# A change to a kernel

A Trainium2 kernel in Tile for eight cores. Each change is traced through the code before it is run; then its result is given, and at the end why.

## The inputs

From the reference program:

~~~python
kernel_name = 'mk_prb_d1_jaxref_r4_c44b06'
~~~

The reference program's inputs, by name, type and shape, before any split over the cores:

~~~text
L0_attn_x: bfloat16 [2, 2048, 256]
L0_attn_W_Q: bfloat16 [16, 64, 256]
L0_attn_b_Q: bfloat16 [16, 64]
L0_attn_W_K: bfloat16 [16, 64, 256]
L0_attn_b_K: bfloat16 [16, 64]
L0_attn_W_V: bfloat16 [16, 64, 256]
L0_attn_b_V: bfloat16 [16, 64]
L0_attn_W_O: bfloat16 [16, 256, 64]
L0_attn_b_O: bfloat16 [256]
L0_ffn_router_weight: bfloat16 [32, 256]
L0_ffn_e_score_correction_bias: bfloat16 [32]
L0_ffn_gate_up_proj: bfloat16 [32, 256, 256]
L0_ffn_down_proj: bfloat16 [32, 256, 128]
L0_ffn_shared_gate: bfloat16 [512, 256]
L0_ffn_shared_up: bfloat16 [512, 256]
L0_ffn_shared_down: bfloat16 [256, 512]
~~~

## The kernel

This version passes the check below.

~~~python
import numpy as np
import ml_dtypes
import concourse.bass as bass
import concourse.tile as tile
from concourse import mybir
from concourse.kernels.custom_comms.mesh import (
    tile_mesh_allgather_device,
    tile_mesh_alltoall_device,
    tile_mesh_reducescatter_device,
)
BF = mybir.dt.bfloat16
F32 = mybir.dt.float32
I32 = mybir.dt.int32
ALU = mybir.AluOpType
ACTF = mybir.ActivationFunctionType
AX = mybir.AxisListType
GROUPS = [list(range(8))]
ROW = 288
ONES2 = float(np.array([0x3F803F80], np.uint32).view(np.float32)[0])
def input_shard_spec():
    heads = ("core_a", "core_b")
    every = ("core_a", "core_b", "hbm")
    return {
        "L0_attn_W_Q": (heads, None, None),
        "L0_attn_W_K": (heads, None, None),
        "L0_attn_W_V": (heads, None, None),
        "L0_attn_b_Q": (heads, None),
        "L0_attn_b_K": (heads, None),
        "L0_ffn_gate_up_proj": (every, None, None),
        "L0_ffn_down_proj": (every, None, None),
    }
def _consts():
    bf = ml_dtypes.bfloat16
    p = np.arange(128)
    ident = np.eye(128)
    same = (p[:, None] // 64) == (p[None, :] // 64)
    tri = (same & (p[:, None] <= p[None, :])).astype(np.float32)
    e = p // 32
    pre = ((e[:, None] == e[None, :]) & (p[:, None] < p[None, :])).astype(np.float32)
    alle = (e[:, None] == e[None, :]).astype(np.float32)
    cbf = np.stack([ident, tri, pre, alle], axis=1).astype(bf)
    j = (p % 32) // 8
    r = p % 8
    base = r * 8 + j * 2
    cf = np.zeros((128, 28), np.float32)
    cf[:, 0] = base
    cf[:, 1] = base + 1
    cf[:, 2] = 4096 + p
    cf[:, 4:20] = (np.arange(16)[None, :] % 4) * 128 + p[:, None]
    for k in range(4):
        cf[:, 20 + k] = e == k
        cf[:, 24 + k] = -1.0 * (e == k)
    return cbf, cf
def kernel(tc: tile.TileContext, ins: dict, outs: list) -> None:
    nc = tc.nc
    out = outs[0]
    x = ins["L0_attn_x"]
    cbf_np, cf_np = _consts()
    cbf_d = nc.inline_tensor(cbf_np, name="cbf_const")
    cf_d = nc.inline_tensor(cf_np, name="cf_const")
    tab_mine = nc.dram_tensor("tab_mine", [512, ROW], BF)
    tab_all = nc.dram_tensor("tab_all", [4096, ROW], BF)
    part_d = nc.dram_tensor("part_d", [4096 + 128, 256], BF)
    rout_d = nc.dram_tensor("rout_d", [512, 256], BF)
    from contextlib import ExitStack
    ctx = ExitStack()
    sb = ctx.enter_context(tc.sbuf_pool(name="sb", bufs=1))
    wk = ctx.enter_context(tc.sbuf_pool(name="wk", bufs=2))
    pp = ctx.enter_context(tc.psum_pool(name="pp", bufs=1))
    ET = mybir.EngineType
    def ps_s():
        return pp.tile([128, 512], F32, name="ps_s", tag="s", bufs=5)
    def ps_r(dt=F32, n=512):
        return pp.tile([128, n], dt, name="ps_r", tag="r", bufs=3)
    ps_st = ps_mi = ps_r
    with ctx, nc.allow_non_contiguous_dma(reason="small loads"), tc.manual_schedule(
        engines={ET.PE, ET.Activation, ET.DVE, ET.Pool, ET.SP}
    ):
        def load_T(eng, name, src, rows, cols):
            t = sb.tile([128, cols // 128, rows], BF, name=name)
            eng.dma_start_transpose(out=t[:], in_=src)
            return t
        pid = nc.sync.partition_id()
        xf = x.rearrange("b t d -> (b t) d")
        xt = []
        for c in range(4):
            t = sb.tile([128, 4, 256], BF, name=f"xt{c}")
            nc.sync.dma_start(
                out=t[:],
                in_=xf[bass.ds(pid % 2 * 2048 + c * 512, 512), :].rearrange("(t p) d -> p t d", p=128),
            )
            xt.append(t)
        wkT = load_T(nc.scalar, "wkT", ins["L0_attn_W_K"].rearrange("h k d -> (h k) d"), 256, 256)
        wqT = load_T(nc.scalar, "wqT", ins["L0_attn_W_Q"].rearrange("h k d -> (h k) d"), 256, 256)
        wvT = load_T(nc.scalar, "wvT", ins["L0_attn_W_V"].rearrange("h k d -> (h k) d"), 256, 256)
        cb = sb.tile([128, 4, 128], BF, name="cb")
        nc.gpsimd.dma_start(out=cb[:], in_=cbf_d[:, :, :])
        ident, tri, pre_m, alle = cb[:, 0, :], cb[:, 1, :], cb[:, 2, :], cb[:, 3, :]
        bqk = sb.tile([128, 4], BF, name="bqk")
        nc.gpsimd.dma_start(out=bqk[:, 2:4], in_=ins["L0_attn_b_K"].rearrange("(a h) k -> (h k) a", a=2))
        nc.gpsimd.dma_start(out=bqk[:, 0:2], in_=ins["L0_attn_b_Q"].rearrange("(a h) k -> (h k) a", a=2))
        pidg = nc.gpsimd.partition_id()
        xo = sb.tile([128, 4, 256], BF, name="xo")
        for b in range(2):
            nc.sync.dma_start(
                out=xo[b * 64:(b + 1) * 64, :, :],
                in_=x[b, :, :].rearrange("(j r p) d -> r p j d", r=8, p=64)[bass.ds(pid, 1), :, :, :].rearrange("r p j d -> (r p) j d"),
            )
        cf = sb.tile([128, 28], F32, name="cf")
        nc.sync.dma_start(out=cf[:], in_=cf_d[:, :])
        eb = sb.tile([128, 32], BF, name="eb")
        nc.sync.dma_start(out=eb[:], in_=ins["L0_ffn_e_score_correction_bias"][:].unsqueeze(0).broadcast_to([128, 32]))
        rwT = load_T(nc.sync, "rwT", ins["L0_ffn_router_weight"][:, :], 32, 256)
        wo_n = sb.tile([128, 2, 16, 64], BF, name="wo_n")
        for dt_ in range(2):
            nc.sync.dma_start(
                out=wo_n[:, dt_, :, :],
                in_=ins["L0_attn_W_O"][:, dt_ * 128:(dt_ + 1) * 128, :].rearrange("h d k -> d h k"),
            )
        sgT = load_T(nc.sync, "sgT", ins["L0_ffn_shared_gate"][:, :], 512, 256)
        suT = load_T(nc.sync, "suT", ins["L0_ffn_shared_up"][:, :], 512, 256)
        sdT = load_T(nc.sync, "sdT", ins["L0_ffn_shared_down"][:, :], 256, 512)
        guT = load_T(nc.sync, "guT", ins["L0_ffn_gate_up_proj"].rearrange("e o h -> (e o) h"), 1024, 256)
        dnT = load_T(nc.sync, "dnT", ins["L0_ffn_down_proj"].rearrange("e h i -> (e h) i"), 1024, 128)
        woT = sb.tile([128, 8, 256], BF, name="woT")
        for dt_ in range(2):
            nc.sync.dma_start_transpose(
                out=woT[:, :, dt_ * 128:(dt_ + 1) * 128],
                in_=wo_n[:, dt_, :, :].rearrange("p h k -> p (h k)"),
            )
        bv = sb.tile([128, 8], BF, name="bv")
        nc.sync.dma_start(out=bv[:], in_=ins["L0_attn_b_V"].rearrange("(a h) k -> (h k) a", a=8))
        bo = sb.tile([128, 256], BF, name="bo")
        nc.sync.dma_start(out=bo[:], in_=ins["L0_attn_b_O"][:].unsqueeze(0).broadcast_to([128, 256]))
        wz = sb.tile([128, 512], BF, name="wz")
        nc.gpsimd.memset(wz[:], 0.0)
        def warm_pe(n, w=512):
            for _ in range(n):
                for k in range(2):
                    ps = ps_s()
                    nc.tensor.matmul(out=ps[:, 0:w], lhsT=wz[:, 0:128], rhs=wz[:, 0:w], start=True, stop=True)
        warm_pe(10)
        QA = [sb.tile([128, 2048], BF, name=f"QA{h}") for h in range(4)]
        KA = [sb.tile([128, 2048], BF, name=f"KA{h}") for h in range(4)]
        V = sb.tile([128, 16, 4, 65], BF, name="V")
        for h in range(4):
            lo = (1 - h % 2) * 64
            nc.vector.memset(QA[h][lo:lo + 64, :].bitcast(F32), 0.0)
            nc.gpsimd.memset(KA[h][lo:lo + 64, :].bitcast(F32), ONES2)
        mcols = [sb.tile([128, 128], BF, name=f"mcol{k}") for k in range(6)]
        for t in mcols:
            nc.gpsimd.memset(t[:], 0.0)
        nc.gpsimd.memset(V[:, :, :, 64:65], 1.0)
        zt = sb.tile([128, 256], BF, name="zt")
        nc.gpsimd.memset(zt[:], 0.0)
        nc.sync.dma_start(
            out=part_d[:, :].rearrange("(n p) c -> p n c", p=128),
            in_=zt[:].unsqueeze(1).broadcast_to([128, 33, 256]),
        )
        iota5 = sb.tile([128, 512], F32, name="iota5")
        nc.gpsimd.iota(iota5[:], [[1, 512]], base=0, channel_multiplier=0, allow_small_or_imprecise_dtypes=True)
        warm = sb.tile([128, 1], F32, name="warm")
        nc.vector.memset(warm[:], 1.0)
        eps = sb.tile([128, 1], F32, name="eps")
        nc.vector.memset(eps[:], 1e-5)
        nc.scalar.activation(out=warm[:], in_=warm[:], func=ACTF.Sqrt)
        bqf = sb.tile([128, 4], F32, name="bqf")
        bq8 = sb.tile([128, 2], F32, name="bq8")
        nc.gpsimd.tensor_copy(out=bqf[:], in_=bqk[:])
        nc.gpsimd.tensor_scalar(out=bq8[:], in0=bqf[:, 0:2], scalar1=0.125, scalar2=None, op0=ALU.mult)
        def ln_stats(src, nm):
            st = wk.tile([128, 4, 6], F32, name=f"st_{nm}", tag="lnst")
            mv = sb.tile([128, 4, 2], F32, name=f"mv_{nm}")
            for i in range(4):
                nc.vector.bn_stats(out=st[:, i, :], in_=src[:, i, :])
            for i in range(4):
                nc.vector.bn_aggr(out=mv[:, i, :], in_=st[:, i, :])
            rs = sb.tile([128, 4], F32, name=f"rs_{nm}")
            nc.scalar.activation(out=rs[:], in_=mv[:, :, 1], func=ACTF.Sqrt, bias=eps[:, 0:1])
            return mv, rs
        xnT = [sb.tile([128, 2, 512], BF, name=f"xnT{c}") for c in range(4)]
        def ln_chunk(c, mv, rs):
            nc.vector.reciprocal(out=rs[:], in_=rs[:])
            xn = wk.tile([128, 4, 256], BF, name="xn")
            for i in (3, 0, 1, 2):
                (nc.gpsimd if i == 3 else nc.vector).tensor_scalar(
                    out=xn[:, i, :], in0=xt[c][:, i, :], scalar1=mv[:, i, 0:1], scalar2=rs[:, i:i + 1],
                    op0=ALU.subtract, op1=ALU.mult,
                )
            pt = ps_st(BF, 1024)
            for dt_ in range(2):
                for i in range(4):
                    nc.tensor.transpose(
                        out=pt[:, dt_ * 512 + i * 128: dt_ * 512 + (i + 1) * 128],
                        in_=xn[:, i, dt_ * 128:(dt_ + 1) * 128], identity=ident,
                    )
            return pt
        def kq_mm(ps, wT, c, pr):
            for dt_ in range(2):
                nc.tensor.matmul(
                    out=ps, lhsT=wT[:, dt_, pr * 128:(pr + 1) * 128], rhs=xnT[c][:, dt_, :],
                    start=dt_ == 0, stop=dt_ == 1,
                )
        def k_evac(ps, c, pr, split=False):
            for par in range(2):
                rows = slice(par * 64, par * 64 + 64)
                if split and par:
                    nc.vector.tensor_scalar(
                        out=KA[2 * pr + par][rows, c * 512:(c + 1) * 512], in0=ps[rows],
                        scalar1=bqf[rows, 2 + pr:3 + pr], scalar2=None, op0=ALU.add,
                    )
                    continue
                nc.scalar.activation(
                    out=KA[2 * pr + par][rows, c * 512:(c + 1) * 512], in_=ps[rows], func=ACTF.Identity,
                    bias=bqf[rows, 2 + pr:3 + pr], scale=1.0,
                )
        def q_evac(ps, c, pr, split=False):
            for par in range(2):
                rows = slice(par * 64, par * 64 + 64)
                if split and par:
                    nc.vector.tensor_scalar(
                        out=QA[2 * pr + par][rows, c * 512:(c + 1) * 512], in0=ps[rows],
                        scalar1=0.125, scalar2=bq8[rows, pr:pr + 1], op0=ALU.mult, op1=ALU.add,
                    )
                    continue
                nc.scalar.activation(
                    out=QA[2 * pr + par][rows, c * 512:(c + 1) * 512], in_=ps[rows], func=ACTF.Identity,
                    bias=bq8[rows, pr:pr + 1], scale=0.125,
                )
        def k_pair(c, pr):
            ps = ps_mi()
            kq_mm(ps[:], wkT, c, pr)
            k_evac(ps[:], c, pr, True)
        def q_pair(c, pr):
            ps = ps_mi()
            kq_mm(ps[:], wqT, c, pr)
            q_evac(ps[:], c, pr, True)
        def v_half(c, hf, ps):
            for k in range(2):
                i = hf * 2 + k
                for dt_ in range(2):
                    nc.tensor.matmul(
                        out=ps[:, k * 256:(k + 1) * 256], lhsT=xnT[c][:, dt_, i * 128:(i + 1) * 128],
                        rhs=wvT[:, dt_, :], start=dt_ == 0, stop=dt_ == 1,
                    )
            nc.scalar.activation(
                out=V[:, c * 4 + hf * 2:c * 4 + hf * 2 + 2, :, 0:64],
                in_=ps.rearrange("p (t h k) -> p t h k", t=2, h=4), func=ACTF.Copy,
            )
        stages = [(c, pr) for c in range(4) for pr in range(2)]
        items = [(s, qt) for s in range(8) for qt in range(4)]
        NI = len(items)
        mxs = {}
        def unit(t, kc):
            s, qt = items[t]
            c, pr = stages[s]
            q0 = c * 512 + qt * 128
            if kc == 0:
                mxs[t] = wk.tile([128, 2, 4], F32, name="mx", bufs=6)
            ps = [ps_s(), ps_s()]
            for k in range(2):
                h = 2 * pr + (1 - k)
                rows = slice((1 - k) * 64, (1 - k) * 64 + 64)
                nc.tensor.matmul(
                    out=ps[k][:], lhsT=QA[h][rows, q0:q0 + 128], rhs=KA[h][rows, kc * 512:(kc + 1) * 512],
                    start=True, stop=True,
                )
            for k in range(2):
                nc.vector.tensor_reduce(out=mxs[t][:, k, kc:kc + 1], in_=ps[k][:], axis=AX.X, op=ALU.max)
        def fin_max(t):
            s, qt = items[t]
            c, pr = stages[s]
            q0 = c * 512 + qt * 128
            mc = mcols[t % 6]
            nc.vector.tensor_reduce(
                out=mc[:].rearrange("p (a b) -> p a b", a=2)[:, :, 0], in_=mxs[t][:], axis=AX.X, op=ALU.max, negate=True)
            if t < 2:
                return
            nc.sync.dma_start(out=QA[2 * pr][64:65, q0:q0 + 128], in_=mc[:, 64:65])
            nc.sync.dma_start(out=QA[2 * pr + 1][0:1, q0:q0 + 128], in_=mc[:, 0:1])
        def fin_pe(t):
            if t >= 2:
                return
            s, qt = items[t]
            c, pr = stages[s]
            q0 = c * 512 + qt * 128
            pt = ps_mi(BF, 128)
            nc.tensor.transpose(out=pt[:], in_=mcols[t % 6][:], identity=ident)
            nc.scalar.activation(out=QA[2 * pr][64:65, q0:q0 + 128], in_=pt[64:65, :], func=ACTF.Copy)
            nc.scalar.activation(out=QA[2 * pr + 1][0:1, q0:q0 + 128], in_=pt[0:1, :], func=ACTF.Copy)
        sts = {}
        avs = {}
        pts = {}
        Ons = {}
        def st_step(g):
            t, k = divmod(g, 8)
            s, qt = items[t]
            c, pr = stages[s]
            h = 2 * pr + k // 4
            q0 = c * 512 + qt * 128
            ps = ps_st()
            for m in range(4):
                kt = (k % 4) * 4 + m
                nc.tensor.matmul(
                    out=ps[:, m * 128:(m + 1) * 128], lhsT=KA[h][:, kt * 128:(kt + 1) * 128],
                    rhs=QA[h][:, q0:q0 + 128], start=True, stop=True,
                )
            pt = wk.tile([128, 512], BF, name="pt", bufs=12)
            nc.scalar.activation(out=pt[:], in_=ps[:], func=ACTF.Exp)
            pts[g] = pt
        def av_burst(j, steps=range(4)):
            t, par = divmod(j, 2)
            s, qt = items[t]
            c, pr = stages[s]
            h = 2 * pr + par
            if steps[0] == 0:
                avs[j] = ps_r(F32, 65)
            av = avs[j]
            for i in steps:
                pt = pts.pop(4 * j + i)
                for m in range(4):
                    kt = i * 4 + m
                    nc.tensor.matmul(
                        out=av[:], lhsT=pt[:, m * 128:(m + 1) * 128], rhs=V[:, kt, h, :],
                        start=kt == 0, stop=kt == 15,
                    )
            if steps[-1] == 3:
                av_fin(t, par, avs.pop(j))
        a2a_src = [sb.tile([128, 8, 64], BF, name=f"a2s{s}") for s in range(8)]
        a2a_dst = [sb.tile([128, 8, 64], BF, name=f"a2d{s}") for s in range(8)]
        avcs = {}
        def av_fin(t, par, av):
            s, qt = items[t]
            if par == 0:
                avcs[t] = wk.tile([128, 2, 65], F32, name="avc")
            avc = avcs[t]
            nc.scalar.activation(out=avc[:, par, :], in_=av[:], func=ACTF.Copy)
            if par == 0:
                return
            rl = wk.tile([128, 2], F32, name="rl")
            nc.vector.reciprocal(out=rl[:], in_=avc[:, :, 64])
            if qt == 0:
                Ons[s] = wk.tile([128, 4, 2, 64], BF, name="On")
            nc.gpsimd.tensor_tensor(
                out=Ons[s][:, qt, :, :], in0=avc[:, :, 0:64],
                in1=rl[:].unsqueeze(2).broadcast_to([128, 2, 64]), op=ALU.mult,
            )
        def a2a(s):
            pt = ps_mi(BF, 512)
            On = Ons.pop(s)
            for qt in range(4):
                nc.tensor.transpose(
                    out=pt[:, qt * 128:(qt + 1) * 128], in_=On[:, qt, :, :].rearrange("p a b -> p (a b)"), identity=ident)
            nc.scalar.activation(out=a2a_src[s][:].rearrange("p r t -> p (r t)"), in_=pt[:], func=ACTF.Copy)
            tile_mesh_alltoall_device(tc, a2a_dst[s][:], a2a_src[s][:], replica_groups=GROUPS)
        sh = {}
        xnf = wk.tile([128, 4, 256], F32, name="xnf", tag="ev")
        tab = sb.tile([128, 4, ROW], BF, name="tab")
        xlo = sb.tile([128, 4, 256], BF, name="xlo")
        xoT = sb.tile([128, 2, 512], BF, name="xoT")
        xlT = sb.tile([128, 2, 512], BF, name="xlT")
        mr = sb.tile([128, 8, 16], BF, name="mr")
        pre = sb.tile([128, 4, 256], F32, name="pre")
        def own_ln():
            mv, rs = stat
            nc.vector.reciprocal(out=rs[:], in_=rs[:])
            for i in range(4):
                nc.gpsimd.tensor_scalar(
                    out=xnf[:, i, :], in0=xo[:, i, :], scalar1=mv[:, i, 0:1], scalar2=rs[:, i:i + 1],
                    op0=ALU.subtract, op1=ALU.mult,
                )
            nc.gpsimd.tensor_copy(out=tab[:, :, 0:256], in_=xnf[:])
            nc.gpsimd.tensor_tensor(out=xlo[:], in0=xnf[:], in1=tab[:, :, 0:256], op=ALU.subtract)
        def own_T(src, dst):
            pt = ps_mi(BF, 1024)
            for dt_ in range(2):
                for i in range(4):
                    nc.tensor.transpose(
                        out=pt[:, dt_ * 512 + i * 128: dt_ * 512 + (i + 1) * 128],
                        in_=src[:, i, dt_ * 128:(dt_ + 1) * 128], identity=ident,
                    )
            nc.scalar.activation(out=dst[:, 0, :], in_=pt[:, 0:512], func=ACTF.Copy)
            nc.vector.tensor_copy(out=dst[:, 1, :], in_=pt[:, 512:1024])
        def router():
            plg = ps_mi(F32, 128)
            for i in range(4):
                n = 0
                for src in (xoT, xlT):
                    for dt_ in range(2):
                        nc.tensor.matmul(
                            out=plg[:, i * 32:(i + 1) * 32], lhsT=src[:, dt_, i * 128:(i + 1) * 128],
                            rhs=rwT[:, dt_, :], start=n == 0, stop=n == 3,
                        )
                        n += 1
            sc = sb.tile([128, 4, 32], F32, name="sc")
            nc.scalar.activation(out=sc[:].rearrange("p a b -> p (a b)"), in_=plg[:], func=ACTF.Tanh, scale=0.5)
            nc.gpsimd.tensor_scalar(out=sc[:], in0=sc[:], scalar1=0.5, scalar2=0.5, op0=ALU.mult, op1=ALU.add)
            scb = sb.tile([128, 4, 32], F32, name="scb")
            nc.gpsimd.tensor_tensor(out=scb[:], in0=sc[:], in1=eb[:].unsqueeze(1).broadcast_to([128, 4, 32]), op=ALU.add)
            mx8 = sb.tile([128, 4, 8], F32, name="mx8")
            for i in range(4):
                nc.vector.max(out=mx8[:, i, :], in_=scb[:, i, :])
            msk = sb.tile([128, 4, 32], F32, name="msk")
            for i in range(4):
                nc.gpsimd.tensor_scalar(out=msk[:, i, :], in0=scb[:, i, :], scalar1=mx8[:, i, 7:8], scalar2=None, op0=ALU.is_ge)
            mk = sb.tile([128, 8, 4, 4], BF, name="mk")
            nc.gpsimd.tensor_copy(out=mk[:], in_=msk[:].rearrange("p j (s e) -> p s j e", s=8))
            wt = sb.tile([128, 4, 32], F32, name="wt")
            nc.gpsimd.tensor_tensor(out=wt[:], in0=sc[:], in1=msk[:], op=ALU.mult)
            sh["wt"] = wt
            tile_mesh_alltoall_device(tc, mr[:], mk[:].rearrange("p s j e -> p s (j e)"), replica_groups=GROUPS)
        def router2():
            wt = sh.pop("wt")
            wsum = sb.tile([128, 4], F32, name="wsum")
            nc.vector.tensor_reduce(out=wsum[:], in_=wt[:], axis=AX.X, op=ALU.add)
            nc.vector.tensor_scalar(out=wsum[:], in0=wsum[:], scalar1=1e-20, scalar2=0.4, op0=ALU.add, op1=ALU.mult)
            nc.vector.reciprocal(out=wsum[:], in_=wsum[:])
            nc.gpsimd.tensor_tensor(out=tab[:, :, 256:288], in0=wt[:], in1=wsum[:].unsqueeze(2).broadcast_to([128, 4, 32]), op=ALU.mult)
            nc.gpsimd.dma_start(out=tab_mine[:, :].rearrange("(j p) f -> p j f", p=128), in_=tab[:])
            tile_mesh_allgather_device(tc, tab_all[:, :], tab_mine[:, :], replica_groups=GROUPS)
        hs = sb.tile([128, 4, 512], BF, name="hs")
        xb = sb.tile([128, 4, 256], F32, name="xb")
        def sh_bias():
            bvb = sb.tile([128, 8, 128], BF, name="bvb")
            nc.gpsimd.tensor_copy(out=bvb[:], in_=bv[:].unsqueeze(2).broadcast_to([128, 8, 128]))
            sh["bvb"] = bvb
        def sh_bias2():
            bias_o = sb.tile([128, 256], F32, name="bias_o")
            bvb = sh.pop("bvb")
            ps = ps_mi(F32, 256)
            for k in range(8):
                nc.tensor.matmul(out=ps[:], lhsT=bvb[:, k, :], rhs=woT[:, k, :], start=k == 0, stop=k == 7)
            nc.vector.tensor_tensor(out=bias_o[:], in0=ps[:], in1=bo[:], op=ALU.add)
            nc.gpsimd.tensor_tensor(out=xb[:], in0=xo[:], in1=bias_o[:].unsqueeze(1).broadcast_to([128, 4, 256]), op=ALU.add)
        def sh_gate(si):
            pg = ps_mi()
            for dt_ in range(2):
                nc.tensor.matmul(out=pg[:], lhsT=sgT[:, dt_, si * 128:(si + 1) * 128], rhs=xoT[:, dt_, :], start=dt_ == 0, stop=dt_ == 1)
            th = wk.tile([128, 512], BF, name="th2")
            nc.scalar.activation(out=th[:], in_=pg[:], func=ACTF.Tanh, scale=0.5)
            a = wk.tile([128, 512], BF, name="sa", tag="eg2")
            nc.vector.tensor_scalar(out=a[:], in0=pg[:], scalar1=0.5, scalar2=None, op0=ALU.mult)
            nc.gpsimd.tensor_tensor(out=th[:], in0=th[:], in1=a[:], op=ALU.mult)
            nc.gpsimd.tensor_tensor(out=a[:], in0=th[:], in1=a[:], op=ALU.add)
            sh[si] = a
        def sh_up(si):
            pu = ps_mi()
            for dt_ in range(2):
                nc.tensor.matmul(out=pu[:], lhsT=suT[:, dt_, si * 128:(si + 1) * 128], rhs=xoT[:, dt_, :], start=dt_ == 0, stop=dt_ == 1)
            u = wk.tile([128, 512], BF, name="eu")
            nc.scalar.activation(out=u[:], in_=pu[:], func=ACTF.Copy)
            nc.gpsimd.tensor_tensor(out=hs[:, si, :], in0=sh.pop(si)[:], in1=u[:], op=ALU.mult)
        def sh_down(i2):
            py = ps_mi()
            for k in range(2):
                i = i2 * 2 + k
                for si in range(4):
                    nc.tensor.matmul(out=py[:, k * 256:(k + 1) * 256], lhsT=hs[:, si, i * 128:(i + 1) * 128], rhs=sdT[:, si, :], start=si == 0, stop=si == 3)
            nc.vector.tensor_tensor(
                out=pre[:, i2 * 2:i2 * 2 + 2, :].rearrange("p a b -> p (a b)"), in0=py[:],
                in1=xb[:, i2 * 2:i2 * 2 + 2, :].rearrange("p a b -> p (a b)"), op=ALU.add)
        idx_g = sb.tile([128, 16], I32, name="idx_g")
        idx_s = sb.tile([128, 16], I32, name="idx_s")
        ext = sb.tile([128, 2, 68], BF, name="ext")
        cnt = sb.tile([128, 2], BF, name="cnt")
        lsb = sb.tile([128, 128], BF, name="lsb")
        ge = sb.tile([128, 2, 2, 512], BF, name="ge")
        exm = sb.tile([128, 2, 4, 2, 68], BF, name="exm")
        r16 = sb.tile([128, 16, 68], F32, name="r16")
        def pos1():
            mperm = sb.tile([128, 4, 4, 8], BF, name="mperm")
            nc.vector.tensor_copy(out=mperm[:], in_=mr[:].rearrange("p r (j e) -> p e j r", e=4))
            pl = ps_mi(F32, 128)
            nc.tensor.matmul(out=pl[:], lhsT=tri, rhs=mperm[:].rearrange("p e j r -> p (e j r)"), start=True, stop=True)
            nc.vector.tensor_copy(out=lsb[:], in_=pl[:])
        def pos2():
            plt = ps_mi(BF, 128)
            nc.tensor.transpose(out=plt[:], in_=lsb[:], identity=ident)
            nc.vector.tensor_copy(out=ext[:, :, 0:64], in_=plt[:].rearrange("p (b t) -> p b t", b=2))
            nc.vector.tensor_copy(out=cnt[:], in_=ext[:, :, 63])
        def pos3():
            pT = ps_mi(F32, 4)
            nc.tensor.matmul(out=pT[:, 0:2], lhsT=pre_m, rhs=cnt[:], start=True, stop=True)
            nc.tensor.matmul(out=pT[:, 2:3], lhsT=alle, rhs=cnt[:, 0:1], start=True, stop=True)
            ts = sb.tile([128, 4], F32, name="ts")
            nc.vector.tensor_copy(out=ts[:, 0:3], in_=pT[:, 0:3])
            nc.vector.tensor_tensor(out=ts[:, 1:2], in0=ts[:, 1:2], in1=ts[:, 2:3], op=ALU.add)
            te = sb.tile([128, 2], F32, name="te")
            nc.vector.tensor_tensor(out=te[:], in0=ts[:, 0:2], in1=cnt[:], op=ALU.add)
            tse = sb.tile([128, 2, 2], F32, name="tse")
            nc.vector.tensor_scalar(out=tse[:, 0, :], in0=ts[:, 0:2], scalar1=512.0, scalar2=None, op0=ALU.min)
            nc.vector.tensor_scalar(out=tse[:, 1, :], in0=te[:], scalar1=512.0, scalar2=None, op0=ALU.min)
            nc.vector.tensor_copy(out=ext[:, :, 64], in_=tse[:, 0, :])
            nc.vector.tensor_tensor(out=ext[:, :, 65], in0=tse[:, 0, :], in1=ext[:, :, 64], op=ALU.subtract)
            nc.vector.tensor_copy(out=ext[:, :, 66], in_=cf[:, 0:2])
            nc.vector.memset(ext[:, :, 67:68], 1.0)
            for a in range(2):
                for b in range(2):
                    nc.gpsimd.tensor_scalar(out=ge[:, a, b, :], in0=iota5[:], scalar1=tse[:, a, b:b + 1], scalar2=None, op0=ALU.is_ge)
        def pos4():
            for a in range(2):
                nc.gpsimd.tensor_tensor(
                    out=exm[:, a, :, :, :].rearrange("p e b f -> p e (b f)"),
                    in0=ext[:].rearrange("p b f -> p (b f)").unsqueeze(1).broadcast_to([128, 4, 136]),
                    in1=cf[:, 20 + 4 * a:24 + 4 * a].unsqueeze(2).broadcast_to([128, 4, 136]), op=ALU.mult)
        def pos5(e):
            pr = ps_mi(F32, 272)
            for k in range(4):
                n = 0
                for a in range(2):
                    for b in range(2):
                        nc.tensor.matmul(
                            out=pr[:, k * 68:(k + 1) * 68], lhsT=ge[:, a, b, k * 128:(k + 1) * 128], rhs=exm[:, a, e, b, :],
                            start=n == 0, stop=n == 3,
                        )
                        n += 1
            nc.scalar.activation(out=r16[:, e * 4:(e + 1) * 4, :].rearrange("p a b -> p (a b)"), in_=pr[:], func=ACTF.Copy)
        def pos6():
            cl = sb.tile([128, 16], F32, name="cl")
            nc.vector.tensor_tensor(out=cl[:], in0=cf[:, 4:20], in1=r16[:, :, 64], op=ALU.subtract)
            nc.vector.tensor_tensor(out=cl[:], in0=cl[:], in1=r16[:, :, 65], op=ALU.subtract)
            cmp = sb.tile([128, 16, 64], BF, name="cmp")
            nc.vector.tensor_tensor(out=cmp[:], in0=r16[:, :, 0:64], in1=cl[:].unsqueeze(2).broadcast_to([128, 16, 64]), op=ALU.is_le)
            tok = sb.tile([128, 16], F32, name="tok")
            nc.vector.tensor_reduce(out=tok[:], in_=cmp[:], axis=AX.X, op=ALU.add)
            nc.vector.scalar_tensor_tensor(out=tok[:], in0=r16[:, :, 66], scalar=64.0, in1=tok[:], op0=ALU.mult, op1=ALU.add)
            nc.vector.tensor_tensor(out=tok[:], in0=tok[:], in1=r16[:, :, 67], op=ALU.mult)
            nc.vector.tensor_copy(out=idx_g[:], in_=tok[:])
            inv = sb.tile([128, 16], F32, name="inv")
            nc.vector.tensor_scalar(out=inv[:], in0=r16[:, :, 67], scalar1=-1.0, scalar2=1.0, op0=ALU.mult, op1=ALU.add)
            nc.vector.scalar_tensor_tensor(out=tok[:], in0=inv[:], scalar=cf[:, 2:3], in1=tok[:], op0=ALU.mult, op1=ALU.add)
            nc.vector.tensor_copy(out=idx_s[:], in_=tok[:])
        xes, wss, egs, eus = {}, {}, {}, {}
        def ex_gather(e):
            xe = wk.tile([128, 4, ROW], BF, name="xe")
            for k in range(4):
                ct = e * 4 + k
                nc.gpsimd.indirect_dma_start(
                    out=xe[:, k, :], out_offset=None, in_=tab_all[:, :],
                    in_offset=bass.IndirectOffsetOnAxis(ap=idx_g[:, ct:ct + 1].bitcast(mybir.dt.uint32), axis=0),
                )
            xes[e] = xe
        def ex_T(e):
            xe = xes[e]
            ws = wk.tile([128, 4], F32, name="ws")
            nc.gpsimd.tensor_scalar(
                out=ws[:].unsqueeze(2), in0=xe[:, :, bass.ds(256 + pidg * 4 + e, 1)], scalar1=0.5, scalar2=None, op0=ALU.mult,
            )
            wss[e] = ws
            xeT = wk.tile([128, 2, 512], BF, name="xeT")
            pt = ps_mi(BF, 1024)
            for dt_ in range(2):
                for k in range(4):
                    nc.tensor.transpose(
                        out=pt[:, dt_ * 512 + k * 128: dt_ * 512 + (k + 1) * 128],
                        in_=xe[:, k, dt_ * 128:(dt_ + 1) * 128], identity=ident,
                    )
            nc.scalar.activation(out=xeT[:, 0, :], in_=pt[:, 0:512], func=ACTF.Copy)
            nc.vector.tensor_copy(out=xeT[:, 1, :], in_=pt[:, 512:1024])
            xes[e] = xeT
        def ex_gate(e):
            xeT = xes[e]
            pg = ps_mi()
            for dt_ in range(2):
                nc.tensor.matmul(out=pg[:], lhsT=guT[:, dt_, e * 256:e * 256 + 128], rhs=xeT[:, dt_, :], start=dt_ == 0, stop=dt_ == 1)
            g = wk.tile([128, 512], BF, name="eg2")
            nc.vector.tensor_scalar(out=g[:], in0=pg[:], scalar1=7.0, scalar2=None, op0=ALU.min)
            th = wk.tile([128, 512], BF, name="th2")
            nc.scalar.activation(out=th[:], in_=g[:], func=ACTF.Tanh, scale=0.5)
            egs[e] = (g, th)
        def ex_up(e):
            xeT = xes.pop(e)
            pu = ps_mi()
            for dt_ in range(2):
                nc.tensor.matmul(out=pu[:], lhsT=guT[:, dt_, e * 256 + 128:e * 256 + 256], rhs=xeT[:, dt_, :], start=dt_ == 0, stop=dt_ == 1)
            u = wk.tile([128, 512], BF, name="eu")
            nc.vector.tensor_scalar(out=u[:], in0=pu[:], scalar1=7.0, scalar2=-7.0, op0=ALU.min, op1=ALU.max)
            g, th = egs.pop(e)
            nc.vector.scalar_tensor_tensor(out=g[:], in0=th[:], scalar=1.0, in1=g[:], op0=ALU.add, op1=ALU.mult)
            hh = wk.tile([128, 512], BF, name="hh")
            nc.gpsimd.tensor_tensor(out=hh[:], in0=u[:], in1=g[:], op=ALU.mult)
            eus[e] = hh
        def ex_down(e, k2):
            hh = eus[e]
            py = ps_mi()
            for k in range(2):
                kk = k2 * 2 + k
                nc.tensor.matmul(out=py[:, k * 256:(k + 1) * 256], lhsT=hh[:, kk * 128:(kk + 1) * 128], rhs=dnT[:, 0, e * 256:(e + 1) * 256], start=True, stop=True)
            for k in range(2):
                kk = k2 * 2 + k
                yw = wk.tile([128, 256], BF, name="yw", bufs=6)
                if k:
                    nc.vector.tensor_scalar(
                        out=yw[:], in0=py[:, k * 256:(k + 1) * 256], scalar1=wss[e][:, kk:kk + 1], scalar2=None, op0=ALU.mult)
                else:
                    nc.scalar.activation(out=yw[:], in_=py[:, k * 256:(k + 1) * 256], func=ACTF.Copy, scale=wss[e][:, kk:kk + 1])
                ct = e * 4 + kk
                nc.gpsimd.indirect_dma_start(
                    out=part_d[:, :], out_offset=bass.IndirectOffsetOnAxis(ap=idx_s[:, ct:ct + 1].bitcast(mybir.dt.uint32), axis=0),
                    in_=yw[:], in_offset=None, compute_op=ALU.add,
                )
        rt = sb.tile([128, 4, 256], BF, name="rt")
        def routed_rs():
            tile_mesh_reducescatter_device(
                tc, rout_d[:, :], part_d[0:4096, :], "R (S n) c -> S n c", replica_groups=GROUPS,
            )
        def routed_load():
            nc.sync.dma_start(out=rt[:], in_=rout_d[:, :].rearrange("(j p) c -> p j c", p=128))
        def routed_add():
            nc.gpsimd.tensor_tensor(out=pre[:], in0=pre[:], in1=rt[:], op=ALU.add)
        def out_part(s):
            c, pr = stages[s]
            ps = ps_mi(F32, 256)
            for n in range(4):
                nc.tensor.matmul(
                    out=ps[:], lhsT=a2a_dst[s][:, 2 * n:2 * n + 2, :].rearrange("p b t -> p (b t)"),
                    rhs=woT[:, n * 2 + pr, :], start=n == 0, stop=n == 3,
                )
            if pr == 0:
                nc.vector.tensor_tensor(out=pre[:, c, :], in0=ps[:], in1=pre[:, c, :], op=ALU.add)
                return
            fin = wk.tile([128, 256], BF, name="fin")
            nc.vector.tensor_tensor(out=fin[:], in0=ps[:], in1=pre[:, c, :], op=ALU.add)
            ev = wk.tile([128, 8, 256], BF, name="ev")
            tile_mesh_allgather_device(tc, ev[:], fin[:], "R p f -> S p R f", replica_groups=GROUPS)
            for b in range(2):
                (nc.sync if b else nc.scalar if c == 3 else nc.sync).dma_start(
                    out=out[b, c * 512:(c + 1) * 512, :].rearrange("(r p) d -> p r d", p=64),
                    in_=ev[b * 64:(b + 1) * 64, :, :],
                )
        bg = {"a": [], "d": [], "n": []}
        def at(kind, j, f, *args):
            bg[kind].append((j, len(bg[kind]), lambda: f(*args)))
        for c, hf in ((2, 1), (3, 0), (3, 1)):
            at("a", 0, lambda c=c, hf=hf: v_half(c, hf, ps_r()[:]))
        at("a", 2, q_pair, 0, 1)
        at("d", 2, k_pair, 0, 1)
        at("a", 3, k_pair, 1, 1)
        at("d", 3, k_pair, 2, 1)
        at("d", 4, k_pair, 3, 1)
        at("n", 2, own_ln)
        at("a", 5, own_T, tab, xoT)
        at("a", 6, own_T, xlo, xlT)
        at("a", 7, router)
        at("n", 8, router2)
        at("a", 8, q_pair, 1, 0)
        at("a", 9, q_pair, 1, 1)
        at("n", 9, sh_bias)
        at("d", 11, pos1)
        at("d", 13, pos2)
        at("d", 15, pos3)
        at("n", 16, pos4)
        for e in range(4):
            at("a", 19 + e, pos5, e)
        at("n", 24, pos6)
        at("n", 24, ex_gather, 0)
        at("n", 25, ex_gather, 1)
        at("a", 10, q_pair, 2, 0)
        at("a", 12, q_pair, 2, 1)
        for si in range(4):
            at("a", (13, 15, 17, 23)[si], sh_gate, si)
            at("a", (14, 16, 18, 24)[si], sh_up, si)
        at("d", 21, sh_bias2)
        at("a", 25, sh_down, 0)
        at("a", 26, sh_down, 1)
        at("d", 27, q_pair, 3, 0)
        at("d", 28, q_pair, 3, 1)
        for e in range(4):
            j0 = 29 + 5 * e
            at("d", j0, ex_T, e)
            at("d", j0 + 1, ex_gate, e)
            if e + 2 < 4:
                at("n", j0 + 1, ex_gather, e + 2)
            at("d", j0 + 2, ex_up, e)
            at("a", j0 + 5, ex_down, e, 0)
            at("a", j0 + 6, ex_down, e, 1)
        for s in range(7):
            at("a", 8 * (s + 1) + 3, a2a, s)
        at("d", 49, out_part, 0)
        at("d", 51, out_part, 2)
        at("d", 53, out_part, 4)
        at("n", 52, routed_rs)
        at("n", 57, routed_load)
        at("n", 59, routed_add)
        at("a", 60, out_part, 1)
        at("a", 61, out_part, 3)
        at("a", 62, out_part, 5)
        at("d", 63, out_part, 6)
        for k in bg:
            bg[k].sort()
        units = [(t, kc) for t in range(NI) for kc in range(4)]
        un = 0
        def emit_units(n):
            nonlocal un
            while un < min(n, len(units)):
                unit(*units[un])
                t_ = units[un][0]
                un += 1
                if sum(1 for u in units[:un] if u[0] == t_) == 4:
                    fin_max(t_)
        def xT_copy(c, pt):
            nc.vector.tensor_copy(out=xnT[c][:].rearrange("p a t -> p (a t)"), in_=pt[:])
        def kq(which, c, pr):
            ps = ps_r()
            kq_mm(ps[:], wkT if which == "k" else wqT, c, pr)
            (k_evac if which == "k" else q_evac)(ps[:], c, pr)
        st0 = ln_stats(xt[0], "c0")
        st1 = ln_stats(xt[1], "c1")
        T0 = ln_chunk(0, *st0)
        warm_pe(2)
        st2 = ln_stats(xt[2], "c2")
        xT_copy(0, T0)
        kq("k", 0, 0)
        kq("q", 0, 0)
        T1 = ln_chunk(1, *st1)
        st3 = ln_stats(xt[3], "c3")
        xT_copy(1, T1)
        kq("k", 1, 0)
        T2 = ln_chunk(2, *st2)
        v_half(0, 0, ps_r()[:])
        xT_copy(2, T2)
        kq("k", 2, 0)
        T3 = ln_chunk(3, *st3)
        emit_units(1)
        xT_copy(3, T3)
        kq("k", 3, 0)
        emit_units(2)
        stat = ln_stats(xo, "o")
        nc.scalar.activation(out=warm[:], in_=warm[:], func=ACTF.Exp)
        v_half(0, 1, ps_r()[:])
        emit_units(3)
        v_half(1, 0, ps_r()[:])
        emit_units(4)
        v_half(1, 1, ps_r()[:])
        emit_units(5)
        v_half(2, 0, ps_r()[:])
        emit_units(6)
        fin_pe(0)
        def slot(kind, j):
            q = bg[kind]
            if q and q[0][0] <= j:
                q.pop(0)[2]()
                while q and (j < 5 or j > 59 or kind == "n") and q[0][0] <= j:
                    q.pop(0)[2]()
        def st2(g):
            for q in (g, g + 1):
                if q < NI * 8:
                    st_step(q)
        NJ = NI * 2
        jd = 0
        for j in range(NJ):
            t, half = divmod(j, 2)
            last = j == NJ - 1
            st2(4 * j)
            if half == (1 if t < 2 else 0) and t + 1 < NI:
                fin_pe(t + 1)
            slot("d", j)
            emit_units(10 + 2 * (j + 1) if j > 4 else 8 + 2 * (j + 1))
            st2(4 * j + 2)
            slot("n", j)
            slot("a", j)
            while jd < j - (2 if j < 2 else 0):
                av_burst(jd)
                jd += 1
        av_burst(NJ - 1)
        assert un == len(units), un
        for k in bg:
            while bg[k]:
                bg[k].pop(0)[2]()
        a2a(7)
        out_part(7)
~~~

## The check

Each version is built for the chip and then run in the instruction-level simulator with its race detector on. The run must end, and the outputs must be finite and agree with the reference within bounds. A version can fail by a data race, a semaphore race, a deadlock, NaN or inf, wrong values, a read of memory that it has not written, or a refusal by the build. The simulator fills memory that was never written with NaN and refuses most reads of bytes that still belong to an earlier tile. Tile gives a tile its slot at its first write; tiles of one tag take their slots in the order in which the code first writes them, while other ready work may be reordered; a deadlock over slots is found when the kernel is built. The race detector takes semaphore waits and drains, with what follows from them, as order. Queue order serves between TensorE's matmuls and transposes, except in the row-tile case below; on another engine it does not order a compute instruction's write after an earlier compute instruction's read, whatever the distance. It also counts as data races, when nothing orders them, two engines on one PSUM bank and 32-partition quadrant, reads included; two matmuls from different row tiles of one tiling mode into one bank and quadrant; and two Pool instructions in which different Q7 cores both read or both write the same 16 partitions, the cores being counted from each operand's start partition. A wait on an engine's compute instruction covers its earlier compute instructions. Most reads of SBUF or PSUM bytes last written under another tensor's name are refused, padding included.

## Change 1, to the kernel above

~~~diff
--- before.py
+++ after.py
@@ -274,12 +274,12 @@
             mc = mcols[t % 6]
             nc.vector.tensor_reduce(
                 out=mc[:].rearrange("p (a b) -> p a b", a=2)[:, :, 0], in_=mxs[t][:], axis=AX.X, op=ALU.max, negate=True)
-            if t < 2:
+            if t < 2 or t > 29:
                 return
             nc.sync.dma_start(out=QA[2 * pr][64:65, q0:q0 + 128], in_=mc[:, 64:65])
             nc.sync.dma_start(out=QA[2 * pr + 1][0:1, q0:q0 + 128], in_=mc[:, 0:1])
         def fin_pe(t):
-            if t >= 2:
+            if 2 <= t <= 29:
                 return
             s, qt = items[t]
             c, pr = stages[s]
@@ -515,21 +515,23 @@
                         )
                         n += 1
             nc.scalar.activation(out=r16[:, e * 4:(e + 1) * 4, :].rearrange("p a b -> p (a b)"), in_=pr[:], func=ACTF.Copy)
-        def pos6():
-            cl = sb.tile([128, 16], F32, name="cl")
-            nc.vector.tensor_tensor(out=cl[:], in0=cf[:, 4:20], in1=r16[:, :, 64], op=ALU.subtract)
-            nc.vector.tensor_tensor(out=cl[:], in0=cl[:], in1=r16[:, :, 65], op=ALU.subtract)
-            cmp = sb.tile([128, 16, 64], BF, name="cmp")
-            nc.vector.tensor_tensor(out=cmp[:], in0=r16[:, :, 0:64], in1=cl[:].unsqueeze(2).broadcast_to([128, 16, 64]), op=ALU.is_le)
-            tok = sb.tile([128, 16], F32, name="tok")
-            nc.vector.tensor_reduce(out=tok[:], in_=cmp[:], axis=AX.X, op=ALU.add)
-            nc.vector.scalar_tensor_tensor(out=tok[:], in0=r16[:, :, 66], scalar=64.0, in1=tok[:], op0=ALU.mult, op1=ALU.add)
-            nc.vector.tensor_tensor(out=tok[:], in0=tok[:], in1=r16[:, :, 67], op=ALU.mult)
-            nc.vector.tensor_copy(out=idx_g[:], in_=tok[:])
-            inv = sb.tile([128, 16], F32, name="inv")
-            nc.vector.tensor_scalar(out=inv[:], in0=r16[:, :, 67], scalar1=-1.0, scalar2=1.0, op0=ALU.mult, op1=ALU.add)
-            nc.vector.scalar_tensor_tensor(out=tok[:], in0=inv[:], scalar=cf[:, 2:3], in1=tok[:], op0=ALU.mult, op1=ALU.add)
-            nc.vector.tensor_copy(out=idx_s[:], in_=tok[:])
+        cl = sb.tile([128, 16], F32, name="cl")
+        cmp = sb.tile([128, 16, 64], BF, name="cmp")
+        tok = sb.tile([128, 16], F32, name="tok")
+        inv = sb.tile([128, 16], F32, name="inv")
+        def pos6(hf):
+            z = slice(hf * 8, hf * 8 + 8)
+            nc.vector.tensor_tensor(out=cl[:, z], in0=cf[:, 4 + hf * 8:12 + hf * 8], in1=r16[:, z, 64], op=ALU.subtract)
+            nc.vector.tensor_tensor(out=cl[:, z], in0=cl[:, z], in1=r16[:, z, 65], op=ALU.subtract)
+            nc.vector.tensor_tensor(out=cmp[:, z], in0=r16[:, z, 0:64], in1=cl[:, z].unsqueeze(2).broadcast_to([128, 8, 64]), op=ALU.is_le)
+            nc.vector.tensor_reduce(out=tok[:, z], in_=cmp[:, z], axis=AX.X, op=ALU.add)
+            nc.vector.scalar_tensor_tensor(out=tok[:, z], in0=r16[:, z, 66], scalar=64.0, in1=tok[:, z], op0=ALU.mult, op1=ALU.add)
+            nc.vector.tensor_tensor(out=tok[:, z], in0=tok[:, z], in1=r16[:, z, 67], op=ALU.mult)
+            nc.vector.tensor_copy(out=idx_g[:, z], in_=tok[:, z])
+            nc.gpsimd.tensor_scalar(out=inv[:, z], in0=r16[:, z, 67], scalar1=-1.0, scalar2=1.0, op0=ALU.mult, op1=ALU.add)
+            nc.gpsimd.tensor_scalar(out=inv[:, z], in0=inv[:, z], scalar1=cf[:, 2:3], scalar2=None, op0=ALU.mult)
+            nc.gpsimd.tensor_tensor(out=inv[:, z], in0=inv[:, z], in1=tok[:, z], op=ALU.add)
+            nc.gpsimd.tensor_copy(out=idx_s[:, z], in_=inv[:, z])
         xes, wss, egs, eus = {}, {}, {}, {}
         def ex_gather(e):
             xe = wk.tile([128, 4, ROW], BF, name="xe")
@@ -651,35 +653,36 @@
         at("d", 15, pos3)
         at("n", 16, pos4)
         for e in range(4):
-            at("a", 19 + e, pos5, e)
-        at("n", 24, pos6)
-        at("n", 24, ex_gather, 0)
+            at("a", 18 + e, pos5, e)
+        at("n", 21, pos6, 0)
+        at("n", 22, ex_gather, 0)
+        at("n", 23, pos6, 1)
         at("n", 25, ex_gather, 1)
         at("a", 10, q_pair, 2, 0)
-        at("a", 12, q_pair, 2, 1)
+        at("a", 13, q_pair, 2, 1)
         for si in range(4):
-            at("a", (13, 15, 17, 23)[si], sh_gate, si)
-            at("a", (14, 16, 18, 24)[si], sh_up, si)
-        at("d", 21, sh_bias2)
-        at("a", 25, sh_down, 0)
-        at("a", 26, sh_down, 1)
-        at("d", 27, q_pair, 3, 0)
-        at("d", 28, q_pair, 3, 1)
+            at("a", (12, 14, 16, 23)[si], sh_gate, si)
+            at("a", (14, 15, 17, 24)[si], sh_up, si)
+        at("d", 20, sh_bias2)
+        at("d", 25, q_pair, 3, 0)
+        at("d", 26, q_pair, 3, 1)
+        at("a", 30, sh_down, 0)
+        at("a", 31, sh_down, 1)
         for e in range(4):
-            j0 = 29 + 5 * e
+            j0 = 28 + 5 * e
             at("d", j0, ex_T, e)
             at("d", j0 + 1, ex_gate, e)
             if e + 2 < 4:
                 at("n", j0 + 1, ex_gather, e + 2)
             at("d", j0 + 2, ex_up, e)
-            at("a", j0 + 5, ex_down, e, 0)
-            at("a", j0 + 6, ex_down, e, 1)
+            at("a", j0 + 4, ex_down, e, 0)
+            at("a", j0 + 5, ex_down, e, 1)
         for s in range(7):
             at("a", 8 * (s + 1) + 3, a2a, s)
-        at("d", 49, out_part, 0)
-        at("d", 51, out_part, 2)
-        at("d", 53, out_part, 4)
-        at("n", 52, routed_rs)
+        at("d", 48, out_part, 0)
+        at("d", 50, out_part, 2)
+        at("d", 52, out_part, 4)
+        at("n", 50, routed_rs)
         at("n", 57, routed_load)
         at("n", 59, routed_add)
         at("a", 60, out_part, 1)
~~~

### Trace

1. The hunks, in order.
 - `fin_max` / `fin_pe`: t = 30 and 31 leave the SP DMA path and take a TensorE transpose into PSUM tag "r", then two ScalarE copies into `QA` rows 64 and 0.
 - `pos6` becomes `pos6(hf)` on columns `z` of `cl`, `cmp`, `tok`, `inv`, `idx_g`, `idx_s`. Four tiles move out of the function. The `inv` arithmetic and `idx_s` go to Pool.
 - Schedule: `pos5` at 18+e, `pos6` at n 21 and n 23, `ex_gather(0)` at n 22, and new slots for `q_pair`, `sh_gate`, `sh_up`, `sh_bias2` and `sh_down`. `j0` is one lower, `ex_down` is at j0+4 and j0+5, three `out_part` calls are one earlier, and `routed_rs` is at 50.

2. `fin_pe(30)`: are the maxima ready? The main loop calls `fin_pe(t + 1)` at `half == 0` for t ≥ 2, so t = 30 is called at j = 58. Through j = 57 the emitted units reach 10 + 2·58 = 126. Item 30 ends with unit 123, so `fin_max(30)` has been emitted. `fin_pe(31)` comes at j = 60, with all 128 units out since j = 58. The consumers are `st_step` for g = 240 at j = 60 and g = 248 at j = 62, both later in program order.

3. `fin_pe` data: `mcols[0]` and `mcols[1]` hold zeros from the memset, with columns 0 and 64 rewritten by `fin_max`. Transposing puts column 64 in row 64 and column 0 in row 0, which matches the DMA sources `mc[:, 64:65]` and `mc[:, 0:1]`. `pt` is [128,128] BF in one bank of tag "r" with three slots, and it is read out at once by two ScalarE copies. This hunk holds.

4. `pos6(hf)` operands: `cf[:, 4 + hf*8:12 + hf*8]` is 4:12 or 12:20, eight columns like `z`. `r16[:, z, 64]` is [128,8]. `cl[:, z].unsqueeze(2).broadcast_to([128, 8, 64])` matches `cmp[:, z]`. The Pool operations read `r16`, `inv`, `cf` and `tok`, all in SBUF, so the PSUM ban on Pool is not touched. `idx_s` = (1−valid)·(4096+p) + tok, the same sum as before, in three Pool steps and a copy. Chained Pool operations stay on the same partitions, and each is written before it is read. The arithmetic is sound if `r16[:, z]` is written.

5. Who writes `r16[:, z]`? Only `pos5(e)`: `out=r16[:, e * 4:(e + 1) * 4, :]`. `pos6(0)` needs e = 0 and 1. `pos6(1)` reads columns 8 to 15 and so needs e = 2 and 3. The question is whether those calls are emitted first, so the queues have to be run.

6. Queue rule: `slot` pops one entry if its j is due, and drains further only while `(j < 5 or j > 59 or kind == "n")`. So between j = 5 and j = 59 the "a" queue yields one entry a trip. Sorting is by (j, insertion index). The sorted "a" list from 10 on is: `q_pair(2,0)` 10, `a2a(0)` 11, `sh_gate(0)` 12, `q_pair(2,1)` 13, `sh_up(0)` 14, `sh_gate(1)` 14, `sh_up(1)` 15, `sh_gate(2)` 16, `sh_up(2)` 17, `pos5(0)` 18, `pos5(1)` 19, `a2a(1)` 19, `pos5(2)` 20, `pos5(3)` 21, `sh_gate(3)` 23, `sh_up(3)` 24, `a2a(2)` 27. In the tie at 19, `pos5` was inserted earlier and goes first.

7. Popping. j = 5 to 9 take the two `own_T`, `router`, `q_pair(1,0)` and `q_pair(1,1)`, with no backlog. j = 10 to 14 take `q_pair(2,0)`, `a2a(0)`, `sh_gate(0)`, `q_pair(2,1)` and `sh_up(0)`. Two entries fall on 14, so from here the queue runs one late: 15 `sh_gate(1)`, 16 `sh_up(1)`, 17 `sh_gate(2)`, 18 `sh_up(2)`, 19 `pos5(0)`, 20 `pos5(1)`, 21 `a2a(1)`, 22 `pos5(2)`, 23 `pos5(3)`.

8. The "n" queue at the same trips: `pos6(0)` is emitted at j = 21, after `pos5(1)` at j = 20. `ex_gather(0)` at 22 uses `idx_g` columns 0 to 3, written. `pos6(1)` is emitted at j = 23. The loop body has `slot("n", j)` and then `slot("a", j)`. At j = 23 `pos6(1)` is therefore emitted before `pos5(3)`.

9. Does the old timing give the same picture, as a check on the count? Before the change the list held one entry each at 13 to 18, then `pos5(0)` at j = 19, `a2a(1)` at 20, and `pos5(1)` to `pos5(3)` at 21, 22 and 23. `pos6` at n 24 follows. So the old version had exactly one trip of room, while the new n 23 falls before the last `pos5`, which still pops at 23.

10. Consequence. `r16` is `sb.tile([128, 16, 68], F32, name="r16")` in a `bufs=1` pool, with no memset and no other writer. `pos6(1)`'s first instruction reads `r16[:, 8:16, 64]`. Columns 8 to 11 come from `pos5(2)`, but 12 to 15 have no writer earlier in program order. Dependencies are tracked from earlier accesses, so nothing makes this read wait for `pos5(3)`; rather, that later write is ordered after the read. The bytes are unwritten, hence NaN-filled. Could reordering rescue it? `tc.manual_schedule` names all five engines, and a traced read-then-write pair keeps its order in any case.

11. Downstream: `cl`, `tok`, `idx_g` and `idx_s` columns 12 to 15 would derive from NaN, and they would serve as row indices in `ex_gather(3)` and `ex_down(3, ·)`. That is later than the read itself.

12. Remaining places. `ex_gather(1)` at n 25 uses columns 4 to 7, from `pos6(0)`. `sh_down(0)` and `sh_down(1)` pop at 30 and 31, after `sh_up(3)` at 25 and `sh_bias2` at 20. `ex_down(0, ·)` pops at 32 and 33, after `ex_up(0)` at d 30. `ex_down(3,1)` pops at 48, before `routed_rs` at n 50. `out_part(4)` at 52 follows `a2a(4)`, popped at 44. `q_pair(3,0)` at d 25 precedes its first unit, 96, emitted at j = 43. None of these fails.

13. Weighing: one fault is found, and it is certain on every schedule, since emission order is fixed by the Python queues. The backlog of one from the double entry at 14, plus `a2a(1)` between `pos5(1)` and `pos5(2)`, puts `pos5(3)` at j = 23 behind `pos6(1)`. The forecast is a read of never-written bytes of `r16[:, 12:16, :]`, met before the NaN could reach an output or an index.

Verdict before the run: it reads memory that it has not written, or goes out of bounds (chance of passing: 3 in 100).

### Result

The version read memory that it had not written, or went out of bounds.

~~~text
concourse.bass_interp.WorkerFailure: Worker process crashed during simulation: 1 (exit code 1), 2 (exit code 1), 3 (exit code 1), 4 (exit code 1), 5 (exit code 1), 6 (exit code 1), 7 (exit code 1), 8 (exit code 1)
Worker 1 raised RuntimeError: Attempt to read data for sbuf tensor r16_279 (id: 86) accessed memory that's partially uninitialized
(The other workers' errors are in this exception's `raised`, and on stderr.)
~~~

## Trying a fix

Steps 8 and 10 found this fault. The message's `r16_279` is `r16`, and "partially uninitialized" fits columns 12 to 15 of `r16[:, 8:16, 64]`. The repair must emit `pos6(1)` after `pos5(3)`; trip 24 does so and still precedes `ex_gather(1)` at 25.

~~~diff
--- before.py
+++ after.py
@@ -657,5 +657,5 @@
         at("n", 21, pos6, 0)
         at("n", 22, ex_gather, 0)
-        at("n", 23, pos6, 1)
+        at("n", 24, pos6, 1)
         at("n", 25, ex_gather, 1)
         at("a", 10, q_pair, 2, 0)
~~~

`pos5(3)` pops at trip 23, so all sixteen columns of `r16` are written in program order before `pos6(1)` at 24. No tile, bank or semaphore count is added, and the first use of index columns 8 to 15 is `ex_gather(2)` at 29. The remaining risk is a fault in the moved `ex_down`, `routed_rs` or `fin_pe` calls that the early stop hid; the recounted queues show none. Chance of passing: 92 in 100.

The patched version passed the check.

The pass confirms that `pos6(1)` at 24 follows `pos5(3)` at 23; the patched version was not run on a chip. The patch cures the fault: emitted after `pos5(3)`, the read now waits for that call's write. It gives up the second half's earlier start, which was one trip against the old `pos6` at 24, and keeps the split. Giving `a2a(1)` the number 22 would bring `pos5(3)` to 22 instead (not run). The pass covers the change's other hunks only together.

## Why change 1 failed

The rule is the code's own: for j from 5 to 59 `slot` pops one "a" entry a trip, so an entry's number is only its earliest trip, and within a trip `slot("n", j)` precedes `slot("a", j)`. Tile orders accesses as they are emitted, so a read emitted first never waits for its writer. Before the change `at("n", 24, pos6)` stood one trip after the last `pos5`.

A chip would be harmed: stale columns become `idx_g` and `idx_s` row indices for expert 3 (not run).

The trace in hindsight. The forecast was right. Steps 7 and 8 decided it, and both hold: the pops with their ties, then the order of the two slots within trip 23. Recounted, the 126 units through j = 57, unit 96 at j = 43 and `a2a(4)` at 44 agree too. The failing run shows nothing of step 11's indices, which it did not reach. The trace named no second fault, and the patched version's pass brought none to light.

To carry over. When work is retimed in queues that release one entry a trip, simulate the pops, ties and backlog included, and compare the writer's real trip, and its place within the trip, with the reader's instead of comparing the requested numbers.
